# A change to a kernel

A Trainium2 kernel in raw Bass. Each change is traced through the code before it is run; then its result is given, and at the end why.

## The inputs

From the reference program:

~~~python
kernel_name = 'mk_flamingo_gated_d1_seqx_r8_66e871'
~~~

The reference program's inputs, by name, type and shape:

~~~text
x: float32 [8, 256, 128]
ctx_1024: float32 [8, 64, 128]
g_xattn: float32 [1]
g_ffn: float32 [1]
L0_xattn_Wq: float32 [128, 128]
L0_xattn_bq: float32 [128]
L0_xattn_Wk: float32 [128, 128]
L0_xattn_bk: float32 [128]
L0_xattn_Wv: float32 [128, 128]
L0_xattn_bv: float32 [128]
L0_xattn_Wo: float32 [128, 128]
L0_xattn_bo: float32 [128]
L0_ffn_w_router: float32 [128, 8]
L0_ffn_w1: float32 [8, 128, 512]
L0_ffn_b1: float32 [8, 512]
L0_ffn_w2: float32 [8, 512, 128]
L0_ffn_b2: float32 [8, 128]
~~~

## The kernel

This version passes the check below. Parts that the changes do not touch are left out, as marked.

~~~python
import concourse.bass as bass
import numpy as np
from concourse import mybir
from contextlib import ExitStack
F32 = mybir.dt.float32
BF16 = mybir.dt.bfloat16
I32 = mybir.dt.int32
U32 = mybir.dt.uint32
ALU = mybir.AluOpType
ACT = mybir.ActivationFunctionType
AX = mybir.AxisListType
P = 128
B, S, D = 8, 256, 128
N = 64
HEADS = 16
HD = D // HEADS
TOPK = 32
E_N = 8
F = 512
FC = F // P
TILES = B * S // P
PAIRS = HEADS // 2
VW = 2 * HD + 2
SCALE = float(HD) ** -0.5
NEG = -3.0e38
DROP = -float(2 ** 100)
HN = N // 2
HALF = TOPK // 2
DROPPED = P * HEADS * (N - TOPK)
EPS = 1e-5
CHUNKS = 2
CT = TILES // CHUNKS
UNITS = CT + E_N - 1
RING = 4
WW = 2 * F + FC + D
C_ID, C_HM, C_IOTA = 0, 128, 144
C_EDGE = C_IOTA + E_N
C_UPTO = C_EDGE + CT
C_UNIT = C_UPTO + E_N * E_N
C_BEFORE = C_UNIT + UNITS
C_W = C_BEFORE + P
LOOPS = ((4, 8), (10, 14))
FIRST_UNITS = 10
def build(nc, t):
    ctx = ExitStack()
    with ctx:
        def sb(name, shape, dt=F32):
            return ctx.enter_context(nc.sbuf_tensor(name, shape, dt))
        def ps(name, shape):
            return ctx.enter_context(nc.psum_tensor(name, shape, F32))
        def sem(name):
            return ctx.enter_context(nc.semaphore(name))
# ... lines 53 to 83 left out
        q_t = sb("q_t", [P, 2, P])
        s_sb = sb("s_sb", [P, 2, HEADS, N])
        hi = sb("hi", [P, HEADS, HN])
        pairs = sb("pairs", [P, 2 * HEADS, HN])
        rest = sb("rest", [P, 2 * HEADS, HN])
        ranks = sb("ranks", [P, 2 * HEADS, HALF])
        cross = sb("cross", [P, HEADS, HALF])
        limit = sb("limit", [P, HEADS])
        row_max = sb("row_max", [P, 2, HEADS])
        z_sb = sb("z_sb", [P, 2, PAIRS, P])
        drop = sb("drop", [P, 2, HEADS, N], BF16)
        drop_copy = sb("drop_copy", [P, HEADS * N], BF16)
        count = sb("count", [P, 1])
        count_all = sb("count_all", [1, 1], I32)
        work = sb("work", [P, HEADS, N])
        work8 = sb("work8", [P, HEADS, 8])
        drop_id = sb("drop_id", [P, P], BF16)
        p_t = sb("p_t", [P, PAIRS, P])
        rden = sb("rden", [P, HEADS])
        cn = sb("cn", [P, D])
        c_t = sb("c_t", [P, P])
        x1_all = sb("x1_all", [P, TILES, D])
        stats2 = sb("stats2", [P, 6])
        mv2 = sb("mv2", [P, 2])
        rstd2 = sb("rstd2", [P, 3])
        xn2 = sb("xn2", [P, 2, D])
        xn2_all = sb("xn2_all", [P, TILES, D])
        xn2_t = sb("xn2_t", [P, P])
        top8 = sb("top8", [P, 8])
# ... lines 113 to 117 left out
        share = sb("share", [P, 1])
        share_all = sb("share_all", [P, TILES])
        chosen = sb("chosen", [P, TILES, E_N], BF16)
        before = sb("before", [P, P], BF16)
        ones_bf = sb("ones_bf", [P, P], BF16)
# ... lines 123 to 130 left out
        slot = sb("slot", [P, CHUNKS, CT], U32)
# ... lines 132 to 155 left out
        ps_l = ps_att[:, 400:408]
        ps_count = ps_att[0:1, 408:409]
        x_first, x_rest = sem("x_first"), sem("x_rest")
        w_q, w_kv, w_late, w_moe, consts_in = sem("w_q"), sem("w_kv"), sem("w_late"), sem("w_moe"), sem("consts_in")
        consts_set, gate_ready = sem("consts_set"), sem("gate_ready")
        k_mm, k_ready, kb_zero, kb_ready = sem("k_mm"), sem("k_ready"), sem("kb_zero"), sem("kb_ready")
        v_mm, vb_zero, v_ready = sem("v_mm"), sem("vb_zero"), sem("v_ready")
        st1_raw, st1, var1, rsq1, r1 = sem("st1_raw"), sem("st1"), sem("var1"), sem("rsq1"), sem("r1")
        xn_ready, xt_mm, xt_ready, q_mm, q_ready = sem("xn_ready"), sem("xt_mm"), sem("xt_ready"), sem("q_mm"), sem("q_ready")
        s_mm, s_ready = sem("s_mm"), sem("s_ready")
        paired, max_ready, negated = sem("paired"), sem("max_ready"), sem("negated")
        found, removed = sem("found"), sem("removed")
        crossed, limit_ready, drop_ready, z_ready = sem("crossed"), sem("limit_ready"), sem("drop_ready"), sem("z_ready")
        count_ready, count_mm, count_read, drop_ok = sem("count_ready"), sem("count_mm"), sem("count_read"), sem("drop_ok")
        drop_id_set, p_mm, pt_ready = sem("drop_id_set"), sem("p_mm"), sem("pt_ready")
        pv_mm, rden_ready, cn_ready, c_mm, ct_ready, o_mm = sem("pv_mm"), sem("rden_ready"), sem("cn_ready"), sem("c_mm"), sem("ct_ready"), sem("o_mm")
        x1_ready = sem("x1_ready")
        st2_raw, st2, var2, rsq2, r2 = sem("st2_raw"), sem("st2"), sem("var2"), sem("rsq2"), sem("r2")
        xn2_kept = sem("xn2_kept")
        xn2_ready, x2_mm, x2_ready, l_mm = sem("xn2_ready"), sem("x2_mm"), sem("x2_ready"), sem("l_mm")
        top_ready, dl_ready, el_ready, idx_ready = sem("top_ready"), sem("dl_ready"), sem("el_ready"), sem("idx_ready")
        share_a, idxf_ready, share_ready, chosen_ready = sem("share_a"), sem("idxf_ready"), sem("share_ready"), sem("chosen_ready")
        rank_mm, plan = sem("rank_mm"), sem("plan")
        slot_ready, expert_ready, scattered, cleared = sem("slot_ready"), sem("expert_ready"), sem("scattered"), sem("cleared")
        zeros_set, before_set = sem("zeros_set"), sem("before_set")
        w_in = [sem(f"w_in{i}") for i in range(RING)]
        xs_in = [sem(f"xs_in{i}") for i in range(RING)]
        xs_mm, xs_ready, h_mm, h_ready, y_mm, y_ready = (sem("xs_mm"), sem("xs_ready"), sem("h_mm"), sem("h_ready"),
                                                        sem("y_mm"), sem("y_ready"))
        y_out, y_in, out_ready, stored = sem("y_out"), sem("y_in"), sem("out_ready"), sem("stored")
        block = ctx.enter_context(nc.Block())
        class Unit:
            def __init__(self, chunk, j, slot, turn):
                self.chunk, self.j, self.slot = chunk, j, slot
                self.n = j + chunk * UNITS
                self.uses = turn + 1 + chunk * len(range(slot, UNITS, RING))
        def run(step_of, first, last):
            def go(eng):
                def peeled(k):
                    j = 2 * (k - FIRST_UNITS)
                    js = range(j, UNITS if k == TILES else j + 2) if FIRST_UNITS <= k <= TILES else ()
                    step_of(k, k % 2, k, k // 2, [Unit(0, j, j % RING, j // RING) for j in js])
                k = first
                for a, b in LOOPS:
                    for k in range(k, min(a, last)):
                        peeled(k)
                    with eng.Fori(a // 2, b // 2) as i:
                        for par in range(2):
                            slots = range(2 * par, 2 * par + 2) if a >= FIRST_UNITS else ()
                            step_of(i * 2 + par, par, None, i,
                                    [Unit(0, i * 4 - 2 * FIRST_UNITS + u, u, i - FIRST_UNITS // 2) for u in slots])
                    k = b
                for k in range(k, last):
                    peeled(k)
            return go
        def second_chunk(eng, unit_of, last=UNITS):
            turns = last // RING
            with eng.Fori(0, turns) as i:
                for u in range(RING):
                    unit_of(Unit(1, i * RING + u, u, i))
            for j in range(turns * RING, last):
                unit_of(Unit(1, j, j % RING, j // RING))
        def has(k, lag):
            return k is None or 0 <= k - lag < TILES
        def later(k, lag, n):
            return k is None or k - lag >= n
        @block.sync
        def _(sp):
            sp.dma_start(x_all[:, 0:2, :], t["x"][:, 0:2, :]).then_inc(x_first, 16)
            sp.dma_start(const[:], t["const"]).then_inc(consts_in, 16)
            sp.dma_start(wq[:], t["wq"]).then_inc(w_q, 16)
            sp.dma_start(bq[:], t["bq"]).then_inc(w_q, 16)
            sp.dma_start(x_all[:, 2:TILES, :], t["x"][:, 2:TILES, :]).then_inc(x_rest, 16)
            sp.wait_ge(zeros_set, 1)
            for ch in range(CHUNKS):
                sp.dma_start(t["xs"][ch].rearrange("(j p) d -> p j d", p=P),
                             zeros[:].unsqueeze(1).to_broadcast([P, UNITS, D])).then_inc(cleared, 16)
            def load(u):
                e = sp.value_load(expert[0:1, u.chunk, bass.ds(u.j, 1)], min_val=0, max_val=E_N - 1)
                sp.dma_start(w_ring[:, u.slot, :], t["w"][bass.ds(e, 1), :, :].rearrange("a p n -> (a p) n")
                             ).then_inc(w_in[u.slot], 16)
                sp.dma_start(xs_ring[:, u.slot, :], t["xs"][u.chunk][bass.ds(u.j * P, P), :]).then_inc(xs_in[u.slot], 16)
            def store_then_load(u, more):
                sp.wait_ge(y_ready, u.n + 3)
                sp.dma_start(t["ys"][u.chunk][bass.ds(u.j * P, P), :],
                             y_all[:, bass.ds(u.j, 1), :].rearrange("p a d -> p (a d)")).then_inc(y_out, 16)
                if more:
                    load(Unit(u.chunk, u.j + RING, u.slot, 0))
            def first_loads(ch):
                sp.wait_ge(expert_ready, ch + 1)
                sp.wait_ge(scattered, 16 * CT * (ch + 1))
                for j in range(RING):
                    load(Unit(ch, j, j, 0))
            first_loads(0)
            with sp.Fori(LOOPS[1][0] // 2, LOOPS[1][1] // 2) as i:
                for u in range(RING):
                    store_then_load(Unit(0, i * RING - 2 * FIRST_UNITS + u, u, 0), True)
            for j in range(2 * (LOOPS[1][1] - FIRST_UNITS), UNITS):
                store_then_load(Unit(0, j, j % RING, 0), j + RING < UNITS)
            first_loads(1)
            turns = (UNITS - RING) // RING
            with sp.Fori(0, turns) as i:
                for u in range(RING):
                    store_then_load(Unit(1, i * RING + u, u, 0), True)
            for j in range(turns * RING, UNITS):
                store_then_load(Unit(1, j, j % RING, 0), j + RING < UNITS)
            for ch in range(CHUNKS):
                for tt in range(CT):
                    sp.wait_ge(out_ready, ch * CT + tt + 1)
                    sp.dma_start(t["out"][:, ch * CT + tt, :], o_sb[:, ch, tt, :]).then_inc(stored, 16)
            sp.wait_ge(stored, 16 * TILES)
        @block.gpsimd
        def _(pool):
# ... lines 269 to 280 left out
            def rsqrt(st_sem, var_sem, rsq_sem, r_sem, mv_, r_, n):
                pool.wait_ge(st_sem, n + 1)
                pool.nop(nofuse=True)
                nc.gpsimd.tensor_scalar(r_[:, 2:3], mv_[:, 1:2], EPS, None, ALU.add).then_inc(var_sem, 1)
                pool.wait_ge(var_sem, n + 1)
                nc.gpsimd.tensor_tensor(r_[:, 0:1], r_[:, 2:3], half_neg[:], ALU.pow).then_inc(rsq_sem, 1)
                pool.wait_ge(rsq_sem, n + 1)
                pool.nop(nofuse=True)
                nc.gpsimd.tensor_scalar(r_[:, 1:2], mv_[:, 0:1], r_[:, 0:1], -1.0, ALU.mult, ALU.mult).then_inc(r_sem, 1)
            def spread_keys(b):
                nc.gpsimd.tensor_tensor(kb[:, b, :, :], k_t[:, b, :].unsqueeze(1).to_broadcast([P, HEADS, N]),
                                        head_mask.unsqueeze(2).to_broadcast([P, HEADS, N]),
                                        ALU.mult).then_inc(kb_ready, 1)
            def scatter(ch):
                pool.wait_ge(cleared, 16 * CHUNKS)
                pool.wait_ge(slot_ready, ch + 1)
                pool.wait_ge(xn2_kept, CT * (ch + 1))
                for tt in range(CT):
                    nc.gpsimd.indirect_dma_start(
                        t["xs"][ch], bass.IndirectOffsetOnAxis(slot[:, ch, tt:tt + 1], 0),
                        xn2_all[:, ch * CT + tt, :], None).then_inc(scattered, 16)
            def gather(ch):
                pool.wait_ge(y_out, 16 * UNITS * (ch + 1))
                for tt in range(CT):
                    nc.gpsimd.indirect_dma_start(
                        y_back[:, ch, tt, :], None, t["ys"][ch],
                        bass.IndirectOffsetOnAxis(slot[:, ch, tt:tt + 1], 0)).then_inc(y_in, 16)
            def step(k, par, kk, half, units):
                if kk == -2:
                    pool.wait_ge(k_ready, 1)
                    spread_keys(0)
                if has(kk, 0):
                    pool.wait_ge(max_ready, k + 1)
                    if later(kk, 0, 2):
                        pool.wait_ge(p_mm, k - 1)
                    nc.gpsimd.tensor_tensor(z_sb[:, par].rearrange("p j (h n) -> p (j h) n", h=2), s_sb[:, par],
                                            row_max[:, par].unsqueeze(2).to_broadcast([P, HEADS, N]),
                                            ALU.subtract).then_inc(z_ready, 1)
                if has(kk, 2):
                    pool.wait_ge(xn2_ready, k - 1)
                    nc.gpsimd.tensor_copy(xn2_all[:, bass.ds(k - 2, 1), :].rearrange("p a d -> p (a d)"), xn2[:, par, :]
                                          ).then_inc(xn2_kept, 1)
                if has(kk, -2):
                    rsqrt(st1, var1, rsq1, r1, mv[:, par, :], rstd[:, par, :], k + 2)
                if kk == -2:
                    for b in range(1, B):
                        spread_keys(b)
                if has(kk, 1):
                    rsqrt(st2, var2, rsq2, r2, mv2[:], rstd2[:], k - 1)
                if kk == CT + 1:
                    scatter(0)
            run(step, -2, TILES + 2)(pool)
            gather(0)
            scatter(1)
            gather(1)
        @block.scalar
        def _(act):
            act.dma_start(wk[:], t["wk"]).then_inc(w_kv, 16)
            act.dma_start(ctx_t[:], t["ctx"]).then_inc(w_kv, 16)
            act.dma_start(bk[:], t["bk"]).then_inc(w_kv, 16)
            act.dma_start(wv[:], t["wv"]).then_inc(w_kv, 16)
            act.dma_start(bv_row[:], t["bv"]).then_inc(w_kv, 16)
            act.dma_start(gates[:], t["gates"]).then_inc(w_late, 16)
# ... lines 344 to 346 left out
            for free_two in (xs_ready, h_ready, y_ready):
                act.sem_inc(free_two, 2)
            def norm(xin, r_, out, r_sem, n, out_sem):
                act.wait_ge(r_sem, n + 1)
                nc.scalar.activation(out, xin, ACT.Identity, scale=r_[:, 0:1], bias=r_[:, 1:2]).then_inc(out_sem, 1)
            def unit_rows(u):
                act.wait_ge(xs_mm, u.n + 1)
                act.wait_ge(h_mm, u.n + 1)
                nc.scalar.activation(xs_t[:, u.slot % 2, :], ps_xs, ACT.Copy).then_inc(xs_ready, 1)
            def unit_hidden(u):
                act.wait_ge(h_mm, u.n + 3)
                act.wait_ge(y_mm, u.n + 1)
                for c in range(FC):
                    last = nc.scalar.activation(h_t[:, u.slot % 2, c, :], ps_h[u.slot % 2][:, c, :], ACT.Relu,
                                                bias=w_ring[:, u.slot, 2 * F + c:2 * F + c + 1])
                last.then_inc(h_ready, 1)
            def unit_out(u):
                act.wait_ge(y_mm, u.n + 3)
                nc.scalar.activation(y_all[:, bass.ds(u.j, 1), :].rearrange("p a d -> p (a d)"), ps_y[u.slot % 2], ACT.Copy
                                     ).then_inc(y_ready, 1)
            def step(k, par, kk, half, units):
                nxt = (par + 1) % 2
                sel, att, rou = has(kk, 0), has(kk, 1), has(kk, 2)
                u = units + [None] * (3 - len(units))
                if att:
                    act.wait_ge(drop_ready, k)
                    if later(kk, 1, 1):
                        act.wait_ge(count_mm, k - 1)
                    nc.scalar.activation(drop_copy[:], drop[:, nxt].rearrange("p h n -> p (h n)"), ACT.Copy,
                                         accum_out=count[:]).then_inc(count_ready, 1)
                if rou:
                    if later(kk, 2, 1):
                        act.wait_ge(xn2_kept, k - 2)
                    norm(x1_all[:, bass.ds(k - 2, 1), :], rstd2, xn2[:, par, :], r2, k - 2, xn2_ready)
                if sel:
                    act.wait_ge(paired, 2 * k + 1)
                    if later(kk, 0, 1):
                        act.wait_ge(found, 4 * k)
                    nc.scalar.activation(pairs[:, HEADS:2 * HEADS, :], hi[:], ACT.Copy, scale=-1.0).then_inc(negated, 1)
                if rou:
                    act.wait_ge(x2_mm, k - 1)
                    nc.scalar.activation(xn2_t[:], ps_x2, ACT.Copy).then_inc(x2_ready, 1)
                if u[0]:
                    unit_rows(u[0])
                    unit_hidden(u[0])
                if rou:
                    act.wait_ge(dl_ready, k - 1)
                    nc.scalar.activation(el[:], dl[:], ACT.Exp, accum_out=esum[:]).then_inc(el_ready, 1)
                if att:
                    act.wait_ge(p_mm, k)
                    if later(kk, 1, 1):
                        act.wait_ge(pv_mm, k - 1)
                    nc.scalar.activation(p_t[:], ps_p, ACT.Exp, scale=SCALE).then_inc(pt_ready, 1)
                if u[1]:
                    unit_rows(u[1])
                if has(kk, -1):
                    act.wait_ge(s_mm, k + 2)
                    if later(kk, -1, 2):
                        act.wait_ge(z_ready, k)
                        act.wait_ge(drop_ok, k)
                    nc.scalar.activation(s_sb[:, nxt], ps_s[:], ACT.Copy).then_inc(s_ready, 1)
                if att:
                    act.wait_ge(c_mm, k)
                    if later(kk, 1, 1):
                        act.wait_ge(o_mm, k - 1)
                    nc.scalar.activation(c_t[:], ps_c, ACT.Copy).then_inc(ct_ready, 1)
                if u[1]:
                    unit_hidden(u[1])
# ... lines 415 to 421 left out
                if u[2]:
                    unit_out(u[2])
                if has(kk, -2):
                    norm(x_all[:, bass.ds(k + 2, 1), :], rstd[:, par, :], xn[:, par, :], r1, k + 2, xn_ready)
                    act.wait_ge(xt_mm, k + 3)
                    nc.scalar.activation(xn_t[:, par, :], ps_xt, ACT.Copy).then_inc(xt_ready, 1)
                    if kk == -2:
                        act.wait_ge(w_q, 32)
                    act.wait_ge(q_mm, k + 3)
                    nc.scalar.activation(q_t[:, par, :], ps_q, ACT.Identity, bias=bq[:]).then_inc(q_ready, 1)
                if kk == -2:
                    act.wait_ge(v_mm, 1)
                    act.wait_ge(vb_zero, 3)
                    for hh in range(2):
                        rows = slice(64 * hh, 64 * hh + 64)
                        src = ps_p[rows, :, :].rearrange("p b (j h d) -> p b j h d", h=2, d=HD)[:, :, :, hh, :]
                        nc.scalar.activation(vb[rows, :, :, hh * HD:hh * HD + HD], src, ACT.Copy).then_inc(v_ready, 1)
                    act.wait_ge(w_late, 64)
                    nc.scalar.activation(tg[:], gates[:], ACT.Tanh).then_inc(gate_ready, 1)
            act.wait_ge(w_kv, 80)
            act.wait_ge(k_mm, 1)
            nc.scalar.activation(k_t[:], ps_s[:, 0:8, :], ACT.Identity, bias=bk[:]).then_inc(k_ready, 1)
            run(step, -2, TILES + 2)(act)
            act.wait_ge(y_out, 16 * UNITS)
            def unit(u):
                unit_rows(u)
                unit_hidden(u)
                unit_out(u)
            second_chunk(act, unit)
        @block.vector
        def _(dve):
            def find(k, r, side):
                src = rest if r else pairs
                for g in range(side * HEADS, side * HEADS + HEADS):
                    last = nc.vector.max(ranks[:, g, 8 * r:8 * r + 8], src[:, g, :])
                last.then_inc(found, 1)
            def remove(k, side):
                dve.wait_ge(found, 4 * k + 1 + side)
                dve.nop(nofuse=True)
                for g in range(side * HEADS, side * HEADS + HEADS):
                    last = nc.vector.match_replace(rest[:, g, :], ranks[:, g, 0:8], pairs[:, g, :], NEG)
                last.then_inc(removed, 1)
            def drop_exactly(par):
                dve.drain()
                nc.vector.tensor_copy(work[:], s_sb[:, par])
                with dve.Fori(0, TOPK // 8):
                    dve.drain()
                    for h in range(HEADS):
                        nc.vector.max(work8[:, h, :], work[:, h, :])
                    dve.drain()
                    for h in range(HEADS):
                        nc.vector.match_replace(work[:, h, :], work8[:, h, :], work[:, h, :], NEG)
                dve.drain()
                nc.vector.tensor_scalar(drop[:, par], work[:], NEG, None, ALU.is_gt)
                dve.drain()
            def check_ties(k, par, kk):
                if not has(kk, 1):
                    return
                nxt = (par + 1) % 2
                dve.wait_ge(count_mm, k)
                nc.vector.tensor_copy(count_all[:], ps_count).then_inc(count_read, 1)
                dve.wait_ge(count_read, k)
                dve.nop(nofuse=True)
                dve.reg_load(left_out, count_all[:])
                with dve.If_ne(left_out, DROPPED):
                    drop_exactly(nxt)
                dve.drain().then_inc(drop_ok, 1)
            def dispatch(ch):
                p0 = 10 * ch + 1
                dve.wait_ge(rank_mm, ch + 1)
                nc.vector.tensor_tensor(full[:], ps_total.unsqueeze(2).to_broadcast([P, E_N, CT]),
                                        edges.unsqueeze(1).to_broadcast([P, E_N, CT]), ALU.is_gt).then_inc(plan, 1)
                dve.wait_ge(plan, p0)
                nc.vector.tensor_reduce(n_units[:], full[:], AX.X, ALU.add).then_inc(plan, 1)
                dve.wait_ge(plan, p0 + 1)
                nc.vector.tensor_tensor(upto[:], n_units[:].unsqueeze(1).to_broadcast([P, E_N, E_N]),
                                        upto_mask.rearrange("p (a b) -> p a b", b=E_N), ALU.mult).then_inc(plan, 1)
                dve.wait_ge(plan, p0 + 2)
                nc.vector.tensor_reduce(last_unit[:], upto[:], AX.X, ALU.add).then_inc(plan, 1)
                dve.wait_ge(plan, p0 + 3)
                nc.vector.tensor_tensor(first_unit[:], last_unit[:], n_units[:], ALU.subtract).then_inc(plan, 1)
                dve.wait_ge(plan, p0 + 4)
                nc.vector.scalar_tensor_tensor(place[:], first_unit[:].unsqueeze(1).to_broadcast([P, CT, E_N]), float(P),
                                               ps_rank, ALU.mult, ALU.add).then_inc(plan, 1)
                dve.wait_ge(plan, p0 + 5)
                nc.vector.tensor_tensor(place_own[:], place[:], chosen[:, ch * CT:ch * CT + CT, :], ALU.mult).then_inc(plan, 1)
                dve.wait_ge(plan, p0 + 6)
                nc.vector.tensor_reduce(slot_f[:], place_own[:], AX.X, ALU.add).then_inc(plan, 1)
                nc.vector.tensor_tensor(past[:], last_unit[0:1, :].unsqueeze(1).to_broadcast([1, UNITS, E_N]),
                                        unit_no[0:1, :].unsqueeze(2).to_broadcast([1, UNITS, E_N]), ALU.is_le).then_inc(plan, 1)
                dve.wait_ge(plan, p0 + 7)
                nc.vector.tensor_copy(slot[:, ch, :], slot_f[:]).then_inc(slot_ready, 1)
                dve.wait_ge(plan, p0 + 8)
                nc.vector.tensor_reduce(expert_f[:], past[:], AX.X, ALU.add).then_inc(plan, 1)
                dve.wait_ge(plan, p0 + 9)
                nc.vector.tensor_scalar(expert[:, ch, :], expert_f[:], float(E_N - 1), None, ALU.min).then_inc(expert_ready, 1)
            def combine(ch):
                for tt in range(CT):
                    tile = ch * CT + tt
                    if tt == 0:
                        dve.wait_ge(y_in, 16 * CT * (ch + 1))
                    nc.vector.scalar_tensor_tensor(o_sb[:, ch, tt, :], y_back[:, ch, tt, :], share_all[:, tile:tile + 1],
                                                   x1_all[:, tile, :], ALU.mult, ALU.add).then_inc(out_ready, 1)
            def step(k, par, kk, half, units):
                nxt = (par + 1) % 2
                sel, att, rou, fr = has(kk, 0), has(kk, 1), has(kk, 2), has(kk, -2)
                if sel:
                    dve.wait_ge(s_ready, k + 1)
                    if later(kk, 0, 1):
                        dve.wait_ge(negated, k)
                    nc.vector.tensor_tensor(hi[:], s_sb[:, par, :, 0:HN], s_sb[:, par, :, HN:N], ALU.max).then_inc(paired, 1)
                    nc.vector.tensor_tensor(pairs[:, 0:HEADS, :], s_sb[:, par, :, 0:HN], s_sb[:, par, :, HN:N], ALU.min
                                            ).then_inc(paired, 1)
                    dve.wait_ge(paired, 2 * k + 1)
                    if later(kk, 0, 2):
                        dve.wait_ge(z_ready, k - 1)
                    nc.vector.tensor_reduce(row_max[:, par], hi[:], AX.X, ALU.max).then_inc(max_ready, 1)
# ... lines 539 to 594 left out
                if sel:
# ... lines 596 to 601 left out
                    dve.wait_ge(crossed, k + 1)
                    nc.vector.tensor_reduce(limit[:], cross[:], AX.X, ALU.max).then_inc(limit_ready, 1)
                if att:
                    dve.wait_ge(o_mm, k)
                    if kk == 1:
                        dve.wait_ge(gate_ready, 1)
                    x1 = x1_all[:, bass.ds(k - 1, 1), :].rearrange("p a d -> p (a d)")
                    nc.vector.scalar_tensor_tensor(x1, ps_o, tg[:, 0:1],
                                                   x_all[:, bass.ds(k - 1, 1), :].rearrange("p a d -> p (a d)"),
                                                   ALU.mult, ALU.add).then_inc(x1_ready, 1)
                if sel:
                    dve.wait_ge(limit_ready, k + 1)
                    if later(kk, 0, 2):
                        dve.wait_ge(p_mm, k - 1)
                    nc.vector.tensor_tensor(drop[:, par], s_sb[:, par], limit[:].unsqueeze(2).to_broadcast([P, HEADS, N]),
                                            ALU.is_le).then_inc(drop_ready, 1)
                if att:
                    dve.wait_ge(x1_ready, k)
                    dve.nop(nofuse=True)
                    nc.vector.bn_stats(stats2[:], x1).then_inc(st2_raw, 1)
                    dve.wait_ge(st2_raw, k)
                    if later(kk, 1, 1):
                        dve.wait_ge(r2, k - 1)
                    dve.nop(nofuse=True)
                    nc.vector.bn_aggr(mv2[:], stats2[:]).then_inc(st2, 1)
# ... lines 627 to 629 left out
            nc.vector.tensor_copy(before[:], const[:, C_BEFORE:C_BEFORE + P]).then_inc(before_set, 1)
            run(step, -2, TILES + 2)(dve)
            dve.wait_ge(chosen_ready, TILES)
            dispatch(1)
            dve.wait_ge(share_ready, TILES)
            combine(0)
            combine(1)
        @block.tensor
        def _(pe):
            def unit_rows(u, fronts):
                pe.wait_ge(xs_in[u.slot], u.uses * 16)
                pe.wait_ge(xs_ready, u.n + 2)
                pe.wait_ge(q_ready, fronts)
                nc.tensor.transpose(ps_xs, xs_ring[:, u.slot, :], ident).then_inc(xs_mm, 1)
            def unit_hidden(u):
                pe.wait_ge(w_in[u.slot], u.uses * 16)
                pe.wait_ge(h_ready, u.n + 1)
                pe.wait_ge(xs_ready, u.n + 3)
                for c in range(FC):
                    last = nc.tensor.matmul(ps_h[u.slot % 2][:, c, :], w_ring[:, u.slot, c * P:c * P + P],
                                            xs_t[:, u.slot % 2, :], start=True, stop=True)
                last.then_inc(h_mm, 1)
            def unit_out(u):
                pe.wait_ge(y_ready, u.n + 1)
                pe.wait_ge(h_ready, u.n + 3)
                y = ps_y[u.slot % 2]
                for c in range(FC):
                    nc.tensor.matmul(y, h_t[:, u.slot % 2, c, :], w_ring[:, u.slot, F + c * D:F + c * D + D],
                                     start=(c == 0), stop=False)
                nc.tensor.matmul(y, ones_row[:], w_ring[0:1, u.slot, 2 * F + FC:WW], start=False, stop=True).then_inc(y_mm, 1)
            def rank(ch):
                pe.wait_ge(chosen_ready, CT * (ch + 1))
                pe.wait_ge(before_set, 1)
                own = chosen[:, ch * CT:ch * CT + CT, :]
                nc.tensor.matmul(ps_rank, before[:], own, start=True, stop=False)
                for tt in range(CT - 1):
                    left = CT - 1 - tt
                    nc.tensor.matmul(ps_rank[:, tt + 1:CT, :], ones_bf[:],
                                     own[:, tt:tt + 1, :].to_broadcast([P, left, E_N]), start=False, stop=(left == 1))
                for tt in range(CT):
                    last = nc.tensor.matmul(ps_total, ones_bf[:], own[:, tt, :], start=(tt == 0), stop=(tt == CT - 1))
                last.then_inc(rank_mm, 1)
            def step(k, par, kk, half, units):
                nxt = (par + 1) % 2
                att = has(kk, 1)
                att_batch, next_batch = (half - 1 + par, half + par) if kk is None else ((kk - 1) // 2, (kk + 1) // 2)
                fronts = k + 2 if kk is None else min(kk + 2, TILES)
                u = units + [None] * (3 - len(units))
                if has(kk, 2):
                    pe.wait_ge(xn2_ready, k - 1)
                    nc.tensor.transpose(ps_x2, xn2[:, par, :], ident).then_inc(x2_mm, 1)
                    pe.wait_ge(x2_ready, k - 1)
                    nc.tensor.matmul(ps_l, xn2_t[:], wr[:], start=True, stop=True).then_inc(l_mm, 1)
                if att:
                    pe.wait_ge(count_ready, k)
                    nc.tensor.matmul(ps_count, count[:], ones_col[:], start=True, stop=True).then_inc(count_mm, 1)
                if u[0]:
                    if kk == FIRST_UNITS:
                        pe.wait_ge(expert_ready, 1)
                    unit_rows(u[0], fronts)
                    unit_hidden(u[0])
                if att:
                    pe.wait_ge(drop_ok, k)
                    pe.wait_ge(z_ready, k)
                    if kk == 1:
                        pe.wait_ge(drop_id_set, 1)
                    pe.wait_ge(s_ready, (k + 1) if kk is None or kk < TILES else TILES)
                    for j in range(PAIRS):
                        nc.tensor.matmul(ps_p[:, j, :], z_sb[:, nxt, j, :], ident, start=True, stop=False, is_transpose=True)
                        last = nc.tensor.matmul(ps_p[:, j, :], drop[:, nxt, 2 * j:2 * j + 2, :].rearrange("p h n -> p (h n)"),
                                                drop_id[:], start=False, stop=True)
                    last.then_inc(p_mm, 1)
                if u[1]:
                    unit_rows(u[1], fronts)
                if att:
                    pe.wait_ge(pt_ready, k)
                    if later(kk, 1, 1):
                        pe.wait_ge(idx_ready, k - 1)
                    for j in range(PAIRS):
                        last = nc.tensor.matmul(ps_pv[:, j, :], p_t[:, j, :],
                                                vb[:, bass.ds(att_batch, 1), j, :].rearrange("p a v -> p (a v)"),
                                                start=True, stop=True)
                    last.then_inc(pv_mm, 1)
                if kk == CT + 1:
                    rank(0)
                if has(kk, -1):
# ... lines 716 to 721 left out
                    for hh in range(2):
                        last = nc.tensor.matmul(ps_s[:, 8 * hh:8 * hh + 8, :], q_t[:, nxt, :],
                                                kb[:, bass.ds(next_batch, 1), 8 * hh:8 * hh + 8, :].rearrange("p a h n -> p (a h n)"),
                                                start=True, stop=True)
                    last.then_inc(s_mm, 1)
                if att:
                    pe.wait_ge(cn_ready, k)
# ... lines 729 to 744 left out
                if has(kk, -2):
                    pe.wait_ge(xn_ready, k + 3)
                    if later(kk, -2, 1):
                        pe.wait_ge(q_ready, k + 2)
                    if units:
# ... lines 750 to 754 left out
                    nc.tensor.matmul(ps_q, wq[:], xn_t[:, par, :], start=True, stop=True).then_inc(q_mm, 1)
            pe.sem_inc(h_mm, 2)
            pe.sem_inc(y_mm, 2)
            pe.wait_ge(w_kv, 80)
            nc.tensor.matmul(ps_s[:, 0:8, :], wk[:], ctx_t[:, :, 0, :], start=True, stop=True).then_inc(k_mm, 1)
            pe.wait_ge(consts_set, 4)
            pe.wait_ge(k_ready, 1)
            for b in range(B):
                nc.tensor.matmul(ps_p[:, b, :], ctx_t[:, b, :, :].rearrange("p a n -> p (a n)"), wv[:], start=True, stop=False)
                last = nc.tensor.matmul(ps_p[:, b, :], ones_row[:], bv_row[:], start=False, stop=True)
            last.then_inc(v_mm, 1)
            pe.wait_ge(consts_in, 16)
            run(step, -2, TILES + 2)(pe)
            rank(1)
            pe.wait_ge(expert_ready, 2)
            def unit(u):
                unit_rows(u, TILES)
                unit_hidden(u)
                unit_out(u)
            second_chunk(pe, unit)
def kernel(**inputs):
    import concourse.bacc as bacc
    from concourse.bass_utils import run_bass_kernel_spmd
    a = {n: np.asarray(v) for n, v in inputs.items()}
    L = "L0_xattn_"
    M = "L0_ffn_"
    const = np.zeros((P, C_W), np.float32)
    const[:, C_ID:C_ID + P] = np.eye(P, dtype=np.float32)
    const[np.arange(P), C_HM + np.arange(P) // HD] = 1.0
    const[:, C_IOTA:C_IOTA + E_N] = np.arange(E_N, dtype=np.float32)
    const[:, C_EDGE:C_EDGE + CT] = P * np.arange(CT)
    const[:, C_UPTO:C_UPTO + E_N * E_N] = np.tril(np.ones((E_N, E_N))).ravel()
    const[:, C_UNIT:C_UNIT + UNITS] = np.arange(UNITS)
    const[:, C_BEFORE:C_BEFORE + P] = np.triu(np.ones((P, P)), 1)
    c = a["ctx_1024"].transpose(2, 0, 1)
    arrays = {
        "x": a["x"].reshape(TILES, P, D).transpose(1, 0, 2),
        "const": const,
        "wq": a[L + "Wq"].T, "wk": a[L + "Wk"].T, "wv": a[L + "Wv"].T, "wo": a[L + "Wo"].T,
        "bq": a[L + "bq"].reshape(P, 1), "bk": a[L + "bk"].reshape(P, 1),
        "bv": a[L + "bv"].reshape(1, D), "bo": a[L + "bo"].reshape(1, D),
        "ctx": np.stack([c, c], axis=2),
        "gates": np.broadcast_to(np.concatenate([a["g_xattn"], a["g_ffn"]])[None, :], (P, 2)),
        "wr": a[M + "w_router"],
        "w": np.concatenate([
            a[M + "w1"],
            a[M + "w2"].reshape(E_N, FC, P, D).transpose(0, 2, 1, 3).reshape(E_N, P, F),
            a[M + "b1"].reshape(E_N, FC, P).transpose(0, 2, 1),
            np.broadcast_to(a[M + "b2"][:, None, :], (E_N, P, D)),
        ], axis=2),
    }
    nc = bacc.Bacc("TRN2", target_bir_lowering=False, num_devices=1)
    t, feed = {}, {}
    for n, v in arrays.items():
        v = np.ascontiguousarray(v)
        feed["in_" + n] = v
        t[n] = nc.dram_tensor("in_" + n, v.shape, F32, kind="ExternalInput").ap()
    out = nc.dram_tensor("out", (TILES, P, D), F32, kind="ExternalOutput").ap()
    t["out"] = out.rearrange("t p d -> p t d")
    for n in ("xs", "ys"):
        t[n] = [nc.dram_tensor(f"{n}{ch}", (UNITS * P, D), F32, kind="Internal").ap() for ch in range(CHUNKS)]
    build(nc, t)
    r = run_bass_kernel_spmd(nc, [feed], core_ids=[0])
    return r.results[0]["out"].reshape(B, S, D)
~~~

## The check

Each version is built for the chip and then run in the instruction-level simulator with its race detector on. The run must end, and the outputs must be finite and agree with the reference within bounds. A version can fail by a data race, a semaphore race, a deadlock, NaN or inf, wrong values, a read of memory that it has not written, or a refusal by the build. The simulator fills memory that was never written with NaN and refuses most reads of bytes that still belong to an earlier tile.

## Change 1, to the kernel above

~~~diff
--- before.py
+++ after.py
@@ -92,7 +92,6 @@
         row_max = sb("row_max", [P, 2, HEADS])
         z_sb = sb("z_sb", [P, 2, PAIRS, P])
         drop = sb("drop", [P, 2, HEADS, N], BF16)
-        drop_copy = sb("drop_copy", [P, HEADS * N], BF16)
         count = sb("count", [P, 1])
         count_all = sb("count_all", [1, 1], I32)
         work = sb("work", [P, HEADS, N])
@@ -166,7 +165,7 @@
         paired, max_ready, negated = sem("paired"), sem("max_ready"), sem("negated")
         found, removed = sem("found"), sem("removed")
         crossed, limit_ready, drop_ready, z_ready = sem("crossed"), sem("limit_ready"), sem("drop_ready"), sem("z_ready")
-        count_ready, count_mm, count_read, drop_ok = sem("count_ready"), sem("count_mm"), sem("count_read"), sem("drop_ok")
+        count_mm, count_read, drop_ok = sem("count_mm"), sem("count_read"), sem("drop_ok")
         drop_id_set, p_mm, pt_ready = sem("drop_id_set"), sem("p_mm"), sem("pt_ready")
         pv_mm, rden_ready, cn_ready, c_mm, ct_ready, o_mm = sem("pv_mm"), sem("rden_ready"), sem("cn_ready"), sem("c_mm"), sem("ct_ready"), sem("o_mm")
         x1_ready = sem("x1_ready")
@@ -182,7 +181,8 @@
         xs_in = [sem(f"xs_in{i}") for i in range(RING)]
         xs_mm, xs_ready, h_mm, h_ready, y_mm, y_ready = (sem("xs_mm"), sem("xs_ready"), sem("h_mm"), sem("h_ready"),
                                                         sem("y_mm"), sem("y_ready"))
-        y_out, y_in, out_ready, stored = sem("y_out"), sem("y_in"), sem("out_ready"), sem("stored")
+        y_out, out_ready, stored = sem("y_out"), sem("out_ready"), sem("stored")
+        y_in = [sem(f"y_in{ch}") for ch in range(CHUNKS)]
         block = ctx.enter_context(nc.Block())
         class Unit:
             def __init__(self, chunk, j, slot, turn):
@@ -208,13 +208,26 @@
                 for k in range(k, last):
                     peeled(k)
             return go
-        def second_chunk(eng, unit_of, last=UNITS):
-            turns = last // RING
+        def second_chunk(eng, rows, hidden, out):
+            def unit(j):
+                return Unit(1, j, j % RING, j // RING)
+            rows(unit(0))
+            rows(unit(1))
+            hidden(unit(0))
+            turns = (UNITS - 2) // RING
             with eng.Fori(0, turns) as i:
-                for u in range(RING):
-                    unit_of(Unit(1, i * RING + u, u, i))
-            for j in range(turns * RING, last):
-                unit_of(Unit(1, j, j % RING, j // RING))
+                def in_turn(j):
+                    return Unit(1, i * RING + j, j % RING, i + j // RING)
+                for j in range(RING):
+                    rows(in_turn(j + 2))
+                    hidden(in_turn(j + 1))
+                    out(in_turn(j))
+            for j in range(turns * RING, UNITS):
+                if j + 2 < UNITS:
+                    rows(unit(j + 2))
+                if j + 1 < UNITS:
+                    hidden(unit(j + 1))
+                out(unit(j))
         def has(k, lag):
             return k is None or 0 <= k - lag < TILES
         def later(k, lag, n):
@@ -304,7 +317,7 @@
                 for tt in range(CT):
                     nc.gpsimd.indirect_dma_start(
                         y_back[:, ch, tt, :], None, t["ys"][ch],
-                        bass.IndirectOffsetOnAxis(slot[:, ch, tt:tt + 1], 0)).then_inc(y_in, 16)
+                        bass.IndirectOffsetOnAxis(slot[:, ch, tt:tt + 1], 0)).then_inc(y_in[ch], 16)
             def step(k, par, kk, half, units):
                 if kk == -2:
                     pool.wait_ge(k_ready, 1)
@@ -330,8 +343,8 @@
                 if kk == CT + 1:
                     scatter(0)
             run(step, -2, TILES + 2)(pool)
+            scatter(1)
             gather(0)
-            scatter(1)
             gather(1)
         @block.scalar
         def _(act):
@@ -368,12 +381,6 @@
                 nxt = (par + 1) % 2
                 sel, att, rou = has(kk, 0), has(kk, 1), has(kk, 2)
                 u = units + [None] * (3 - len(units))
-                if att:
-                    act.wait_ge(drop_ready, k)
-                    if later(kk, 1, 1):
-                        act.wait_ge(count_mm, k - 1)
-                    nc.scalar.activation(drop_copy[:], drop[:, nxt].rearrange("p h n -> p (h n)"), ACT.Copy,
-                                         accum_out=count[:]).then_inc(count_ready, 1)
                 if rou:
                     if later(kk, 2, 1):
                         act.wait_ge(xn2_kept, k - 2)
@@ -386,6 +393,11 @@
                 if rou:
                     act.wait_ge(x2_mm, k - 1)
                     nc.scalar.activation(xn2_t[:], ps_x2, ACT.Copy).then_inc(x2_ready, 1)
+                if att:
+                    act.wait_ge(count_mm, k)
+                    if later(kk, 1, 1):
+                        act.wait_ge(drop_ok, k - 1)
+                    nc.scalar.activation(count_all[:], ps_count, ACT.Copy).then_inc(count_read, 1)
                 if u[0]:
                     unit_rows(u[0])
                     unit_hidden(u[0])
@@ -443,11 +455,7 @@
             nc.scalar.activation(k_t[:], ps_s[:, 0:8, :], ACT.Identity, bias=bk[:]).then_inc(k_ready, 1)
             run(step, -2, TILES + 2)(act)
             act.wait_ge(y_out, 16 * UNITS)
-            def unit(u):
-                unit_rows(u)
-                unit_hidden(u)
-                unit_out(u)
-            second_chunk(act, unit)
+            second_chunk(act, unit_rows, unit_hidden, unit_out)
         @block.vector
         def _(dve):
             def find(k, r, side):
@@ -478,14 +486,12 @@
                 if not has(kk, 1):
                     return
                 nxt = (par + 1) % 2
-                dve.wait_ge(count_mm, k)
-                nc.vector.tensor_copy(count_all[:], ps_count).then_inc(count_read, 1)
                 dve.wait_ge(count_read, k)
                 dve.nop(nofuse=True)
                 dve.reg_load(left_out, count_all[:])
                 with dve.If_ne(left_out, DROPPED):
                     drop_exactly(nxt)
-                dve.drain().then_inc(drop_ok, 1)
+                dve.sem_inc(drop_ok, 1)
             def dispatch(ch):
                 p0 = 10 * ch + 1
                 dve.wait_ge(rank_mm, ch + 1)
@@ -519,7 +525,7 @@
                 for tt in range(CT):
                     tile = ch * CT + tt
                     if tt == 0:
-                        dve.wait_ge(y_in, 16 * CT * (ch + 1))
+                        dve.wait_ge(y_in[ch], 16 * CT)
                     nc.vector.scalar_tensor_tensor(o_sb[:, ch, tt, :], y_back[:, ch, tt, :], share_all[:, tile:tile + 1],
                                                    x1_all[:, tile, :], ALU.mult, ALU.add).then_inc(out_ready, 1)
             def step(k, par, kk, half, units):
@@ -613,8 +619,11 @@
                     dve.wait_ge(limit_ready, k + 1)
                     if later(kk, 0, 2):
                         dve.wait_ge(p_mm, k - 1)
-                    nc.vector.tensor_tensor(drop[:, par], s_sb[:, par], limit[:].unsqueeze(2).to_broadcast([P, HEADS, N]),
-                                            ALU.is_le).then_inc(drop_ready, 1)
+                    if later(kk, 0, 1):
+                        dve.wait_ge(count_mm, k)
+                    nc.vector.scalar_tensor_tensor(drop[:, par], s_sb[:, par], 0.0,
+                                                   limit[:].unsqueeze(2).to_broadcast([P, HEADS, N]),
+                                                   ALU.add, ALU.is_le, accum_out=count[:]).then_inc(drop_ready, 1)
                 if att:
                     dve.wait_ge(x1_ready, k)
                     dve.nop(nofuse=True)
@@ -681,7 +690,7 @@
                     pe.wait_ge(x2_ready, k - 1)
                     nc.tensor.matmul(ps_l, xn2_t[:], wr[:], start=True, stop=True).then_inc(l_mm, 1)
                 if att:
-                    pe.wait_ge(count_ready, k)
+                    pe.wait_ge(drop_ready, k)
                     nc.tensor.matmul(ps_count, count[:], ones_col[:], start=True, stop=True).then_inc(count_mm, 1)
                 if u[0]:
                     if kk == FIRST_UNITS:
@@ -767,11 +776,7 @@
             run(step, -2, TILES + 2)(pe)
             rank(1)
             pe.wait_ge(expert_ready, 2)
-            def unit(u):
-                unit_rows(u, TILES)
-                unit_hidden(u)
-                unit_out(u)
-            second_chunk(pe, unit)
+            second_chunk(pe, lambda u: unit_rows(u, TILES), unit_hidden, unit_out)
 def kernel(**inputs):
     import concourse.bacc as bacc
     from concourse.bass_utils import run_bass_kernel_spmd
~~~

### Trace

1. Inventory, in diff order.
- `drop_copy` goes; semaphore `count_ready` goes.
- `y_in` becomes one semaphore per chunk.
- `second_chunk` becomes a pipeline: rows(j+2), hidden(j+1), out(j).
- `gather` increments `y_in[ch]`; `scatter(1)` moves ahead of `gather(0)`.
- ACT loses the drop copy and gains the `ps_count` to `count_all` copy.
- ACT and PE call the new `second_chunk`.
- `check_ties` loses its copy; `drop_ok` comes from `dve.sem_inc`.
- `combine` waits for `y_in[ch]` at 128.
- The drop mask becomes `scalar_tensor_tensor` with `accum_out=count[:]`, with an added `count_mm` wait.
- The PE count matmul waits for `drop_ready`.

2. Who writes `count` before PE reads it? DVE at step k writes it for tile k with `.then_inc(drop_ready, 1)`, reaching k+1. PE at step 1 waits `drop_ready` 1, so tile 0 is counted; at step 16 it waits 16, from step 15. Overwrite: DVE at step 1 waits `count_mm` 1, which is tile 0's matmul; at step 7, 7. Step 0 has no earlier reader. `count` is ordered both ways.

3. Is the new operand form legal? `s_sb` is fp32 in SBUF, `limit` is broadcast fp32, output bf16, accumulator fp32 [P, 1]. Adding 0.0 leaves the comparison alone. The Trainium skill (VectorE page) describes an accumulator output as a main instruction plus an accumulator read. It does not say which reduction this form uses; the original ACT form has the same keyword. With a sum, each partition yields 512 and the total is 65536 = `DROPPED`. If ties or another reduction made it differ, `If_ne` runs `drop_exactly`, which computes the same selection from `s_sb`. Values survive either way; what remains is whether the builder takes the keyword.

4. `count_all` chain. ACT waits `count_mm` k, writes, increments `count_read`; DVE waits `count_read` k, then `reg_load`. ACT's next write waits `drop_ok` k-1, and `dve.sem_inc(drop_ok, 1)` follows the branch on the loaded register, so the load has returned. First trip, step 1: no wait and no earlier reader. 65536 converts exactly to int32, and the destination is SBUF.

5. Does the lost drain expose anything? The PSUM page warns that a sequencer increment says nothing of engine work in flight. Besides ACT overwriting `count_all`, consumers of `drop_ok` k are PE reading `drop[:, nxt]` and ACT overwriting `s_sb[:, nxt]`, both tile k-1. Untaken branch: DVE passed `count_read` k, which needs `count_mm` k, which needs `drop_ready` k, the completion of the mask op that read `s_sb` last. The earlier `hi` and `pairs` reads precede it on a strict FIFO queue. Taken branch: `drop_exactly` ends in `dve.drain()`. Covered.

6. A wait that left with the ACT copy: `drop_ready` k at the head of the step. Did it guard `pairs[:, HEADS:]` against DVE `match_replace` of the prior tile? `act.wait_ge(paired, 2 * k + 1)` is an increment from DVE step k, after all of step k-1. At steps 16 and 17 there is no negation; `el` is guarded by `dl_ready`. These stay ordered.

7. PSUM bank of `ps_count`. `ps_att[:, 400:408]` is `ps_l`; 144+128+128 = 400 suggests pv, c and o sit there too. PE order in a step is `ps_l`, `ps_count`, later pv. ACT reads after `count_mm` k, so both matmuls are finished. The next write, pv, waits `pt_ready` k, which ACT gives after the count copy. The next `ps_l` write waits `xn2_ready` k, also later on ACT. Before the count write, the DVE read of `ps_o` in step k-1 precedes `drop_ready` k.

8. Can DVE read `ps_l` while ACT reads `ps_count`? The PSUM page counts read against read on one bank and quadrant as a collision. The `ps_l` read and the `check_ties` call are in lines left out. In the passing version a `ps_l` read placed before `check_ties` would have run against the PE count write, which waits for no `top_ready`; if it is placed after, `count_read` k now orders it behind the ACT read. The printed lines favour the second placement but do not prove it.

9. Deadlock in the new order at step k? ACT passes `paired` 2k+1 and `x2_mm` k-1, then wants `count_mm` k. PE needs `drop_ready` k from DVE step k-1 and `x2_ready` k-1 from ACT just before. `paired` is at the head of DVE's step, before `check_ties`. No cycle.

10. Pool order. `scatter(1)` waits `slot_ready` 2, from `dispatch(1)` after PE `rank(1)`; none of that needs `gather(0)`. Could its increments satisfy SP's `scattered` 128 wait? `rank(1)` follows PE's chunk 0 units, which need `xs_in` from loads behind that wait, so no. `first_loads(1)` wants 256, the full total. `y_out` at 240: chunk 1 outputs exist only after ACT's own `y_out` wait. Split `y_in` gives 8*16 = 128 each, so no mixing.

11. `second_chunk`: UNITS = 15, turns = 13//4 = 3. Loop outs 0..11, rows to 13, hidden to 12. Tail: j=12 gives rows 14, hidden 13, out 12; j=13 hidden 14, out 13; j=14 out 14. `in_turn(5)` has slot 1, turn i+1. Each unit occurs once.

12. Semaphores, first trip, n=15. PE rows 15 waits `xs_ready` 17, holding after chunk 0. ACT rows 15 wants `xs_mm` 16, `h_mm` 16. PE rows 16 wants `xs_ready` 18; ACT rows 16 wants `h_mm` 17 = 2+15. PE hidden 15 gives 18, and ACT hidden 15 waits 18. PE rows 17 wants 19; ACT rows 17 wants `h_mm` 18. PE out 15 wants `h_ready` 18. Units 14 and 15 share parity 0, but ACT's `y_out` wait retires unit 14 before rows 15, and PE hidden 15 and out 15 follow ACT's work.

13. Ring reuse: rows for j=4 needs SP's reload of slot 0 after `y_ready` 18, from out 0; PE issues out 0 two inner iterations earlier. At the end, rows 14 (slot 2) needs out 10, issued earlier. No cycle.

14. New bank pairs: PE out(n+1) may write `ps_y` while ACT out(n) reads the other. In `run`, ACT's `unit_hidden(u[1])` precedes any first `unit_out`, since all earlier ACT lines are printed, so that pair already overlapped. `ps_xs` against `ps_y` was possible in the old loop as well. Each `ps_h` is 4*128 fp32, a whole bank's worth, so hidden(n+2) against out(n) would meet only if it were aliased; the allocation is not printed.

15. Weighing: no fault follows from the printed lines. The riskiest access is ACT's read of `ps_count`, closed by `act.wait_ge(count_mm, k)` before it and `dve.wait_ge(count_read, k)` plus `pt_ready` after it. Residual risk is the accumulator keyword and the unseen bank layout. The forecast is a pass.

Verdict before the run: it passes the check (chance of passing: 80 in 100).

### Result

The version passed the check.

## Why change 1 passed

A near version failed with a semaphore race:

~~~text
SemaphoreRace: Pool (I-1110) increments semaphore 191:y_in from 128 to 144 and is not ordered after DVE (I-4649)'s wait for it >= 128, which can be met by Pool (I-1085) (incremented it to 16), Pool (I-1088) (incremented it to 32), Pool (I-1091) (incremented it to 48), Pool (I-1094) (incremented it to 64), Pool (I-1097) (incremented it to 80), Pool (I-1100) (incremented it to 96), Pool (I-1103) (incremented it to 112), Pool (I-1106) (incremented it to 128) and also by Pool (I-1088) (incremented it to 32), Pool (I-1091) (incremented it to 48), Pool (I-1094) (incremented it to 64), Pool (I-1097) (incremented it to 80), Pool (I-1100) (incremented it to 96), Pool (I-1103) (incremented it to 112), [cut]
~~~

From that version to this one:

~~~diff
--- before.py
+++ after.py
@@ -182,5 +182,6 @@
         xs_mm, xs_ready, h_mm, h_ready, y_mm, y_ready = (sem("xs_mm"), sem("xs_ready"), sem("h_mm"), sem("h_ready"),
                                                         sem("y_mm"), sem("y_ready"))
-        y_out, y_in, out_ready, stored = sem("y_out"), sem("y_in"), sem("out_ready"), sem("stored")
+        y_out, out_ready, stored = sem("y_out"), sem("out_ready"), sem("stored")
+        y_in = [sem(f"y_in{ch}") for ch in range(CHUNKS)]
         block = ctx.enter_context(nc.Block())
         class Unit:
@@ -317,5 +318,5 @@
                     nc.gpsimd.indirect_dma_start(
                         y_back[:, ch, tt, :], None, t["ys"][ch],
-                        bass.IndirectOffsetOnAxis(slot[:, ch, tt:tt + 1], 0)).then_inc(y_in, 16)
+                        bass.IndirectOffsetOnAxis(slot[:, ch, tt:tt + 1], 0)).then_inc(y_in[ch], 16)
             def step(k, par, kk, half, units):
                 if kk == -2:
@@ -525,5 +526,5 @@
                     tile = ch * CT + tt
                     if tt == 0:
-                        dve.wait_ge(y_in, 16 * CT * (ch + 1))
+                        dve.wait_ge(y_in[ch], 16 * CT)
                     nc.vector.scalar_tensor_tensor(o_sb[:, ch, tt, :], y_back[:, ch, tt, :], share_all[:, tile:tile + 1],
                                                    x1_all[:, tile, :], ALU.mult, ALU.add).then_inc(out_ready, 1)
~~~

The place most likely to break is the reordered tail of the Pool queue. With `scatter(1)` first, `gather(1)` directly follows `gather(0)`. Its only wait is `pool.wait_ge(y_out, 16 * UNITS * (ch + 1))`, i.e. 480, which says nothing of whether the first eight gathers have landed.

In the near version both gathers incremented one `y_in`. DVE's `combine(0)` waits for 16*8 = 128. The message says I-1085 to I-1106 can meet that wait, and so can a set that leaves out I-1085. I-1110, likely the first gather of chunk 1, is not ordered after the wait.

The passing version uses `.then_inc(y_in[ch], 16)` and `dve.wait_ge(y_in[ch], 16 * CT)`. Each semaphore gets exactly eight increments of 16, so only the full set reaches 128.

The rule comes from the message; the Trainium skill (DMA page) gives the same one: DMAs in flight that share a semaphore can fill each other's count.

In the kernel before the change the shared `y_in` was likely protected by the order. `scatter(1)` came after `gather(0)`, and chunk 1's `y_out` increments depend on `scattered` at 256. That holds if `scattered` reaches 256 only after `gather(0)`'s increments, which puts `gather(1)`'s increments after the ones that the wait counts; the printed message does not settle it. Not run on a chip.

The trace in hindsight. The forecast was right. Step 10 decided it: "Split `y_in` gives 8*16 = 128 each, so no mixing", and the near version's message shows exactly that mixing. Step 15 ranked ACT's `ps_count` read as riskiest instead; no run shown breaks there. The counts 65536, 240, 256, three turns, and the `xs_ready` and `h_mm` values 17, 18 and 19 recompute correctly. Steps 8 and 14 rested on left-out lines (the `ps_l` read, the call of `check_ties`, ACT's missing lines, the bank allocation), and step 7 guessed the layout from 144+128+128. The pass settles for the checker that the build takes `accum_out` in this form and that no bank conflict was reported; neither is settled for the chip.

To carry over. When DMA batches on one queue are reordered so that two counting on one semaphore can be in flight together, check whether an increment of the later batch can help meet the wait meant for the earlier; a semaphore per batch, waited at its full count, excludes that.
